# A change to a kernel

A Trainium2 kernel in raw Bass. Each change is traced through the code before it is run; then its result is given, and at the end why.

## The inputs

From the reference program:

~~~python
kernel_name = 'mk_vit_tower_d1_tok_img1024_r4_37fb39'
~~~

The reference program's inputs, by name, type and shape:

~~~text
x: float32 [64, 3, 96, 96]
L0_tok_ln1_g: float32 [768]
L0_tok_ln1_b: float32 [768]
L0_tok_W_proj: float32 [768, 256]
L0_tok_b_proj: float32 [256]
L0_tok_ln2_g: float32 [256]
L0_tok_ln2_b: float32 [256]
L0_tok_cls_token: float32 [1, 1, 256]
L0_tok_pos_emb: float32 [1, 37, 256]
L0_attn_Wd_q_w: float32 [256, 128]
L0_attn_Wd_q_b: float32 [128]
L0_attn_Wu_q_w: float32 [128, 256]
L0_attn_Wu_q_b: float32 [256]
L0_attn_Wq_r_w: float32 [128, 256]
L0_attn_Wq_r_b: float32 [256]
L0_attn_Wk_r_w: float32 [256, 256]
L0_attn_Wk_r_b: float32 [256]
L0_attn_Wd_kv_w: float32 [256, 128]
L0_attn_Wd_kv_b: float32 [128]
L0_attn_Wu_k_w: float32 [128, 256]
L0_attn_Wu_k_b: float32 [256]
L0_attn_Wu_v_w: float32 [128, 256]
L0_attn_Wu_v_b: float32 [256]
L0_attn_Wo_w: float32 [256, 256]
L0_attn_Wo_b: float32 [256]
L0_ffn_Wr: float32 [256, 8]
L0_ffn_br: float32 [8]
L0_ffn_Wi: float32 [8, 256, 1024]
L0_ffn_bi: float32 [8, 1024]
L0_ffn_Wg: float32 [8, 256, 1024]
L0_ffn_bg: float32 [8, 1024]
L0_ffn_Wo: float32 [8, 1024, 256]
L0_ffn_bo: float32 [8, 256]
L0_ffn_gamma: float32 [8, 256]
L0_ffn_beta: float32 [8, 256]
~~~

## The kernel

This version passes the check below. Parts that the changes do not touch are left out, as marked.

~~~python
import concourse.bass as bass
from concourse import mybir
from contextlib import ExitStack
IMAGES, PATCHES, TOKENS, DIM = 64, 36, 37, 256
PATCH_DIM = 768
ALL_TOKENS = IMAGES * TOKENS
PER_GROUP = 3
GROUPS = -(-IMAGES // PER_GROUP)
ROWS = PER_GROUP * TOKENS
HEADS, HEAD_DIM = 16, 16
LATENT = 128
EXPERTS, TOP, FFN = 8, 2, 1024
SLOT = 128
X_BUFFERS = 8
CODE = 5
SLOTS = (ALL_TOKENS * TOP + EXPERTS * (SLOT - 1)) // SLOT
CHUNKS = 8
CHUNK = ALL_TOKENS // CHUNKS
CHUNK_IMAGES = CHUNK // TOKENS
# ... lines 20 to 34 stand in the diff
        start += w
    return out, start
# ... lines 37 to 43 stand in the diff
    cols, const_width = constant_columns()
    whole = ExitStack()
    with whole:
        def sb(name, shape, dt=f32, ctx=whole):
            return ctx.enter_context(nc.sbuf_tensor(name, shape, dt))
        def pb(name, shape, ctx, dt=f32):
            return ctx.enter_context(nc.psum_tensor(name, shape, dt))
        def sem(name):
            return whole.enter_context(nc.semaphore(name))
        const = sb("const", [128, const_width])
        def cst(which, p=128):
# ... lines 55 to 61 stand in the diff
        early = ExitStack()
        def eb(name, shape, dt=f32):
            return sb(name, shape, dt, early)
        resid = eb("resid", [ROWS, GROUPS * DIM])
# ... lines 66 to 73 left out
        wr_sb = eb("wr_sb", [128, 2, EXPERTS])
# ... lines 75 to 77 left out
        ln2_g, ln2_b, cls_row, b_proj, b_v, b_o = (rowb[:, i * DIM:(i + 1) * DIM] for i in range(6))
        b_router = rowb[:, 6 * DIM:6 * DIM + EXPERTS]
# ... lines 80 to 87 stand in the diff
        wproj_sb = ob("wproj_sb", [128, 6, DIM])
        bias_raw = ob("bias_raw", [128, BIAS_COLS])
# ... lines 90 to 103 left out
        ln_ve = ob("ln_ve", [ROWS, 2, 3])
        ln_sd = ob("ln_sd", [ROWS, 2, 3])
# ... lines 106 to 112 stand in the diff
        rot = sb("rot", [128, 2, 3, CHUNK], f32, two)
        two.close()
# ... lines 115 to 125 left out
        inv_sum = tb("inv_sum", [ROWS, 2, HEADS])
        att = tb("att", [ROWS, 2, DIM])
# ... lines 128 to 148 stand in the diff
        def lb(name, shape, dt=f32):
            return sb(name, shape, dt, late)
# ... lines 151 to 153 left out
        wo_hl = [lb(f"wo_{p}", [128, 2 * WSZ], f32r) for p in ("hi", "lo")]
        bias_sb = lb("bias_sb", [2, 2 * WSZ], f32r)
# ... lines 156 to 162 stand in the diff
        hid = lb("hid", [128, 2, 512])
        hidT = [lb(f"hidT_{p}", [128, 2, 8, 128], f32r) for p in ("hi", "lo")]
        y_res = lb("y_res", [128, DIM])
        y_norm = lb("y_norm", [128, 2, DIM])
# ... lines 167 to 173 stand in the diff
        y_int = lb("y_int", [128, 2], i32)
# ... lines 175 to 189 stand in the diff
        def need(eng, name, n):
            if isinstance(n, int) and n <= 0:
                return
            eng.wait_ge(S[name], n)
        def need_first(eng, name, n):
            if isinstance(n, int) and n <= 0:
                return
            eng.wait_ge(S[name], n)
            eng.nop(nofuse=True)
# ... lines 199 to 207 left out
        def slot_groups(eng, group, tail):
            group(0, 0, 4)
            with eng.Fori(0, (SLOTS - 4 - tail) // X_BUFFERS) as turn:
                group(turn * X_BUFFERS + 4, 4, X_BUFFERS)
            if tail:
                group(SLOTS - tail, 4, tail)
        def live(g):
            return not isinstance(g, int) or 0 <= g < GROUPS
        def rows_of(g):
            return images_of(g) * TOKENS
# ... lines 218 to 225 left out
        def _(sp):
# ... lines 227 to 247 left out
            def out_high(q):
                need(sp, "piece_hi", q + 1)
                sp.dma_start(weight_hi[ds(q * 128, 128), :], hi_piece[:, :].bitcast(f32)).then_inc(S["hi_stored"], 16)
            def out_low(q):
                need(sp, "piece_lo", 2 * q + 2)
                sp.dma_start(weight_lo[ds(q * 128, 128), :], lo_piece[:, :].bitcast(f32)).then_inc(S["lo_stored"], 16)
            def piece_in(q):
                need(sp, "piece_lo", 2 * q)
                sp.dma_start(raw_piece[:, :], expert_weights[ds(q * 128, 128), :]).then_inc(S["piece_loaded"], 16)
            def within(pair, lo, hi):
                return not isinstance(pair, int) or lo <= pair < hi
            sp.wait_ge(S["bias_c"], 2)
            sp.dma_start(bias_parts.rearrange("t (p n) -> p t n", n=BIAS_COLS), bias_hl[:, :, :].bitcast(f32)).then_inc(S["bias_stored"], 16)
            def phase1(s, par, pair):
                if not (isinstance(s, int) and (s < 2 or s >= GROUPS)):
                    load_x(s, par)
                if par == 1:
                    if within(pair, 1, PIECES_EARLY + 1):
                        out_high(pair - 1)
                    if within(pair, 0, PIECES_EARLY):
                        piece_in(pair)
# ... lines 269 to 281 stand in the diff
                    q, late = PIECES_EARLY + pair, PIECES - PIECES_EARLY
                    if within(pair, 1, late + 1):
# ... lines 284 to 289 left out
                if live(g):
                    n = rows_of(g)
                    need(sp, "resid_done", g + 1)
                    sp.dma_start(out[ds(g * ROWS, n), :], resid[0:n, ds(g * DIM, DIM)]).then_inc(S["resid_stored"], 16)
            sweep(sp, body=phase3, **P3)
            sp.wait_ge(S["hi_stored"], 16 * PIECES)
# ... lines 296 to 301 stand in the diff
                need(sp, "up_loaded", UP_LOADS * e)
                need(sp, "down_loaded", DOWN_LOADS * e)
                need(sp, "rows5_loaded", 16 * e)
                if e >= 2:
                    if e == 2:
                        sp.wait_ge(S["plan_ready"], 1)
# ... lines 308 to 310 left out
                def load_part(j, name):
                    q = 3 * e + j
                    for dst, src in zip((wi_hl, wg_hl, wo_hl)[j], (weight_hi, weight_lo)):
                        sp.dma_start(dst[:, to].bitcast(f32), src[q * 128:(q + 1) * 128, :]).then_inc(S[name], 16)
                load_part(0, "up_loaded")
                load_part(1, "up_loaded")
                if e == 0:
                    sp.wait_ge(S["route_in"], 1)
# ... lines 319 to 323 left out
                if e >= 2:
                    sp.wait_ge(S["y_out_ready"], done + 1)
                sp.dma_start(exp_rows[:, (e % 2) * 2 * DIM:(e % 2 + 1) * 2 * DIM],
# ... lines 327 to 337 stand in the diff
            pool.tensor_tensor(bias_hl[:, 1, :], bias_raw[:, :], bias_hl[:, 0, :].bitcast(f32), ALU.subtract).then_inc(S["bias_c"], 1)
            def split_piece(pair, base, limit, half):
# ... lines 340 to 346 left out
                pool.tensor_tensor(lo_piece[:, part], raw_piece[:, part], hi_piece[:, part].bitcast(f32), ALU.subtract).then_inc(S["piece_lo"], 1)
            def phase1(s, par, pair):
                g = s - 3
                if live(g):
# ... lines 351 to 355 left out
                    pool.tensor_tensor(here, here, add_rows[0:n, :], ALU.add).then_inc(S["resid_c"], 1)
# ... lines 357 to 359 left out
            pool.wait_ge(S["rows_loaded"], 16 * (2 + PER_GROUP))
            pool.wait_ge(S["setup_c"], 4)
# ... lines 362 to 368 stand in the diff
                    need_first(pool, "scores_ps", 2 * (s - 1))
                    k_src = kT[:, 0, ds(s * ROWS, m * TOKENS)].rearrange("p (i t) -> p i t", t=TOKENS)
                    pool.tensor_tensor(
                        k_blocks[:, par, 0, 0:m * HEAD_SPAN].rearrange("p (i h t) -> p i h t", i=m, h=8),
                        k_src.unsqueeze(2).broadcast_to([128, m, 8, TOKENS]),
                        cst(C_HEAD).unsqueeze(1).unsqueeze(3).broadcast_to([128, m, 8, TOKENS]), ALU.mult).then_inc(S["keys_ready"], 1)
                    need_first(pool, "v_ps", s - 1)
                    pool.tensor_copy(lat_g[:, par, 0:m * TOKENS], latT[:, ds(s * ROWS, m * TOKENS)]).then_inc(S["keys_ready"], 1)
                if par == 1:
# ... lines 378 to 395 stand in the diff
                need_first(pool, "y_scaled_c", 2 * j + 1)
# ... lines 397 to 412 stand in the diff
            A = act.activation
            def phase1(s, par, pair):
# ... lines 415 to 425 left out
                A(ln_sd[:, par, :], ln_ve[:, par, :], ACT.Sqrt).then_inc(S["std_ready"], 1)
                g = s - 5
                if live(g):
                    n = rows_of(g)
                    need(act, "x1T_ps", g + 1)
                    A(x1T[:, :, ds(g * ROWS, n)], bank[4][:, 0:2 * ROWS].rearrange("p (k n) -> p k n", k=2)[:, :, 0:n],
                      ACT.Copy).then_inc(S["x1T_ready"], 1)
# ... lines 433 to 449 left out
            def phase3(s, par, pair):
# ... lines 451 to 471 left out
                if live(s):
                    m = images_of(s)
                    need(act, "scores_ps", 2 * (s - 1))
                    A(q_pad[:, par, :, :].rearrange("p h (i w) -> p h i w", i=PER_GROUP)[:, :, 0:m, 0:TOKENS],
                      qT[:, :, ds(s * ROWS, m * TOKENS)].rearrange("p h (i t) -> p h i t", t=TOKENS), ACT.Copy).then_inc(S["queries_ready"], 1)
                    k_src = kT[:, 1, ds(s * ROWS, m * TOKENS)].rearrange("p (i t) -> p i t", t=TOKENS)
                    blocks = k_blocks[:, par, 1, 0:m * HEAD_SPAN].rearrange("p (i h t) -> p i h t", i=m, h=8)
                    for h in range(8):
                        ins = A(blocks[:, :, h, :], k_src, ACT.Copy, scale=cst(C_HEAD)[:, h:h + 1])
                    ins.then_inc(S["keys_act_ready"], 1)
# ... lines 482 to 501 stand in the diff
                A(xsT[0][:, par, :, :], bank[7][:, 0:256].rearrange("p (k n) -> p k n", k=2), ACT.Copy).then_inc(S["xs_hi"], 1)
            def gated(j, c):
                need(act, "ug_ps", 2 * j + c + 2)
                need(act, "hid_ready", 2 * (j - 1) + c + 1)
                A(act_u[:, c, :], bank[2 * c][:, :], ACT.Gelu).then_inc(S["gelu_c"], 1)
                A(act_g[:, c, :], bank[2 * c + 1][:, :], ACT.Tanh, scale=0.5).then_inc(S["gelu_c"], 1)
            def split_hidden(j, par, c):
                need(act, "hidT_ps", 2 * j + c + 1)
                need(act, "y_ps", j)
                A(hidT[0][:, par, 4 * c:4 * c + 4, :], bank[4 + c][:, :].rearrange("p (k n) -> p k n", k=4), ACT.Copy, scale=0.5).then_inc(S["hid_hi"], 1)
            def slot(j, buf, first, last):
# ... lines 513 to 515 left out
                    split_hidden(j - 1, 1 - par, 1)
                if not last:
# ... lines 518 to 531 stand in the diff
        @block.vector
        def _(v):
            v.memset(x_in[:, :, :], 0.0).then_inc(S["setup_done"], 1)
            v.memset(ln_mv[:, :, :, :], 1.0).then_inc(S["setup_c"], 1)
            v.wait_ge(S["const_loaded"], 16)
            v.wait_ge(S["rows_loaded"], 16 * (2 + PER_GROUP))
            is_patch, is_cls = cst(C_PATCH, ROWS)[:, 0:1], cst(C_PATCH, ROWS)[:, 1:2]
            v.tensor_scalar(mul_rows[:, :], ln2_g, is_patch, None, ALU.mult).then_inc(S["setup_c"], 1)
            v.scalar_tensor_tensor(tmp_rows[:, :], ln2_b, is_patch, pos_sb[:, :], ALU.mult, ALU.add).then_inc(S["setup_c"], 1)
            v.wait_ge(S["setup_c"], 3)
            v.scalar_tensor_tensor(add_rows[:, :], cls_row, is_cls, tmp_rows[:, :], ALU.mult, ALU.add).then_inc(S["setup_c"], 1)
            def round_piece(pair, base, limit):
# ... lines 544 to 548 left out
                v.tensor_copy(hi_piece[:, :], raw_piece[:, :]).then_inc(S["piece_hi"], 1)
# ... lines 550 to 616 left out
            v.wait_ge(S["weights_loaded"], 16 * 6)
            def phase2(c, par, pair):
                for j in range(4):
# ... lines 620 to 629 left out
                    v.scalar_tensor_tensor(im(t[0]), im(ps[0]), colb[:, bcol:bcol + 1], table[0], ALU.add, ALU.mult).then_inc(S["rope_c"], 1)
                    v.scalar_tensor_tensor(im(t[1]), im(ps[1]), colb[:, bcol + 2:bcol + 3], table[1], ALU.add, ALU.mult).then_inc(S["rope_c"], 1)
                    need(v, "rope_c", tri * 4 + 1)
                    v.scalar_tensor_tensor(t[2], ps[2], colb[:, bcol + 4:bcol + 5], t[0], ALU.add, ALU.add).then_inc(S["rope_c"], 1)
                    need(v, "rope_c", tri * 4 + 3)
                    v.tensor_tensor((qT if q else kT)[:, half, ds(c * CHUNK, CHUNK)], t[2], t[1], ALU.add).then_inc(S["rope_c"], 1)
# ... lines 636 to 642 stand in the diff
            def copy_round(g, gp, r):
                n = rows_of(g)
# ... lines 645 to 701 left out
            def step(ins):
                count[0] += 1
                ins.then_inc(S["route_c"], 1)
                v.wait_ge(S["route_c"], count[0])
# ... lines 706 to 709 left out
            ins.then_inc(S["ln4_c"], 1)
            v.wait_ge(S["ln4_c"], GROUPS + 1)
            v.tensor_scalar(sc4[:, 0, :], mv4[:, :, 1], 1e-5, None, ALU.add).then_inc(S["ln4_c"], 1)
            v.wait_ge(S["sd4_ready"], 1)
            step(v.reciprocal(sc4[:, 2, :], sc4[:, 1, :]))
            step(v.tensor_tensor(sc4[:, 3, :], sc4[:, 2, :], sc4[:, 2, :], ALU.mult))
            step(v.tensor_tensor(sc4[:, 4, :], sc4[:, 3, :], sc4[:, 0, :], ALU.mult))
            step(v.tensor_scalar(sc4[:, 5, :], sc4[:, 4, :], -0.5, 1.5, ALU.mult, ALU.add))
# ... lines 718 to 732 stand in the diff
                                 bank[2][0:ROWS, 0:full].rearrange("p (g e) -> p g e", e=EXPERTS),
# ... lines 734 to 736 left out
            v.tensor_tensor(L(1), L(0), per_token(sm[0]), ALU.subtract).then_inc(S["route_in"], 1)
            v.wait_ge(S["exp4_ready"], 1)
# ... lines 739 to 742 left out
            def pick(src, best, sel, a, b):
# ... lines 744 to 747 left out
                step(v.tensor_tensor(sel, L(b), per_token(sm[3]), ALU.is_equal))
# ... lines 749 to 799 stand in the diff
                v.wait_ge(S["code_c"], i + 1)
                ahead = CODE - 2 - i
                lo, hi = max(0, -ahead), SLOTS - max(0, ahead)
                if i == 0:
                    v.tensor_copy(code[:, 0, lo:hi], smap_sum[:, lo + ahead:hi + ahead]).then_inc(S["code_c"], 1)
                else:
                    v.scalar_tensor_tensor(code[:, i, lo:hi], code[:, i - 1, lo:hi], float(EXPERTS), smap_sum[:, lo + ahead:hi + ahead],
                                           ALU.mult, ALU.add).then_inc(S["code_c"], 1)
# ... lines 808 to 814 stand in the diff
            v.memset(hid[0:2, 0, 0:128], 1.0).then_inc(S["ones_ready"], 1)
# ... lines 816 to 823 left out
            def gate(j, c):
                need(v, "gelu_c", 4 * j + 2 * c + 2)
                need(v, "hidT_ps", 2 * (j - 1) + c + 1)
                v.scalar_tensor_tensor(hid[:, c, :], act_g[:, c, :], 1.0, act_u[:, c, :], ALU.add, ALU.mult).then_inc(S["hid_ready"], 1)
# ... lines 828 to 876 left out
            def group(j, buf, count):
# ... lines 878 to 887 left out
        def _(pe):
            mm, tr = pe.matmul, pe.transpose
# ... lines 890 to 944 left out
            def phase3(s, par, pair):
# ... lines 946 to 990 left out
                if live(gb):
                    n, gp = rows_of(gb), 1 - par
                    need(pe, "v_ready", gb)
                    mm(bank[4][0:n, 0:DIM], lat_g[:, gp, 0:n], wvo_sb[:, 0, :], start=True, stop=True).then_inc(S["v_ps"], 1)
# ... lines 995 to 1008 left out
                    values_round(3)
# ... lines 1010 to 1036 stand in the diff
                need(pe, f"xs_loaded{buf}", (j - buf) * (16 // X_BUFFERS) + 16)
                need(pe, "xs_lo", j)
# ... lines 1039 to 1041 left out
            def up(j, par, c, e, w0):
# ... lines 1043 to 1046 left out
                for t, w in enumerate((wi_hl, wg_hl)):
                    dst = bank[2 * c + t][:, :]
                    mm(dst, ones2[:, :], bias_sb[:, ds(w0 + t * FFN + c * 512, 512)], start=True, stop=False)
                    for k in range(2):
                        at = ds(w0 + k * FFN + c * 512, 512)
# ... lines 1052 to 1061 left out
            def down(j, par, e):
# ... lines 1063 to 1067 left out
                for k in range(8):
                    at = ds(w0 + k * DIM, DIM)
# ... lines 1070 to 1088 left out
            def group(j, buf, count):
# ... lines 1090 to 1100 left out
def kernel(**inputs):
# ... lines 1102 to 1108 left out
    cols, width = constant_columns()
    consts = np.zeros((128, width), np.float32)
    p = np.arange(128)[:, None]
    def put(which, a):
        lo, hi = cols[which]
        consts[:, lo:hi] = np.broadcast_to(a, (128, hi - lo))
# ... lines 1115 to 1120 left out
    put(C_RANK, np.tile(EXPERTS - np.arange(EXPERTS), GROUPS)[None])
    put(C_VALID, p + ROWS * np.arange(GROUPS)[None] < ALL_TOKENS)
# ... lines 1123 to 1130 stand in the diff
    sign = np.tile(np.array([-1.0, 1.0], np.float32), half)[:, None]
    rope = np.stack([np.repeat(np.cos(angle).T, 2, axis=0), np.repeat(np.sin(angle).T, 2, axis=0) * sign]).astype(np.float32)
# ... lines 1133 to 1161 left out
    arrays = {k: np.ascontiguousarray(t) for k, t in arrays.items()}
    f32 = mybir.dt.float32
# ... lines 1164 to 1170 stand in the diff
    build(nc, **args)
    r = run(nc, [arrays], core_ids=[0])
    return r.results[0]["out"][:ALL_TOKENS].reshape(IMAGES, TOKENS, DIM)
~~~

## The check

Each version is built for the chip and then run in the instruction-level simulator with its race detector on. The run must end, and the outputs must be finite and agree with the reference within bounds. A version can fail by a data race, a semaphore race, a deadlock, NaN or inf, wrong values, a read of memory that it has not written, or a refusal by the build. The simulator fills memory that was never written with NaN and refuses most reads of bytes that still belong to an earlier tile. The race detector takes semaphore waits and drains, with what follows from them, as order. Queue order serves between TensorE's matmuls and transposes, except in the row-tile case below; on another engine it does not order a compute instruction's write after an earlier compute instruction's read, whatever the distance. It also counts as data races, when nothing orders them, two engines on one PSUM bank and 32-partition quadrant, reads included; two matmuls from different row tiles of one tiling mode into one bank and quadrant; and two Pool instructions in which different Q7 cores both read or both write the same 16 partitions, the cores being counted from each operand's start partition. A wait on an engine's compute instruction covers its earlier compute instructions. Most reads of SBUF or PSUM bytes last written under another tensor's name are refused, padding included.

## Change 1, to the kernel above

~~~diff
--- before.py
+++ after.py
@@ -20,15 +20,13 @@
 SCORE_SCALE = float(1.0 / (HEADS + 2 * LATENT) ** 0.5)
 HEAD_SPAN = TOKENS * (HEADS // 2)
 ROUND = 4
-ROW_TOKEN, ROW_WEIGHT = DIM, DIM + 1
-ROW = DIM + 1 + EXPERTS
 PIECE = 2 * FFN
 PIECES = 3 * EXPERTS
 PIECES_EARLY = 12
 BIAS_COLS = EXPERTS * (2 * FFN + DIM) // 128
-C_IDENT, C_BEFORE, C_ONES, C_HEAD, C_IMAGE, C_PATCH, C_RANK, C_VALID, C_THRESH, C_SLOTNO, C_NOT_IMAGE, C_TOKEN, C_PAD = range(13)
+C_IDENT, C_BEFORE, C_ONES, C_HEAD, C_IMAGE, C_PATCH, C_RANK, C_VALID, C_THRESH, C_SLOTNO, C_NOT_IMAGE, C_TOKEN, C_PAD, C_ROW = range(14)
 def constant_columns():
-    widths = [128, ROWS, ROWS, 8, 3, 2, GROUPS * 8, GROUPS, 8 * 19, SLOTS * 8, 3, GROUPS, 1]
+    widths = [128, ROWS, ROWS, 8, 3, 2, GROUPS * 8, GROUPS, 8 * 19, SLOTS * 8, 3, GROUPS, 1, 128]
     start, out = 0, []
     for w in widths:
         out.append((start, start + w))
@@ -37,7 +35,7 @@
 def images_of(g):
     return IMAGES - PER_GROUP * (GROUPS - 1) if isinstance(g, int) and g == GROUPS - 1 else PER_GROUP
 def build(nc, patches, consts, w_proj, rows_pack, pos, wd, wq, wk, wv_o, cols_pack, rope, w_router,
-          expert_weights, expert_bias, expert_rows, out, slots_in, bias_parts, weight_hi, weight_lo):
+          expert_weights, expert_bias, expert_rows, out, x2_rows, bias_parts, weight_hi, weight_lo):
     f32, f32r, i32 = mybir.dt.float32, mybir.dt.float32r, mybir.dt.int32
     ALU, ACT, AX = mybir.AluOpType, mybir.ActivationFunctionType, mybir.AxisListType
     ds = bass.ds
@@ -55,7 +53,8 @@
             a, b = cols[which]
             return const[0:p, a:b]
         ident = cst(C_IDENT)
-        choice_row = sb("choice_row", [ROWS, TOP, GROUPS], i32)
+        slot_token = sb("slot_token", [128, SLOTS], i32)
+        slot_weight = sb("slot_weight", [128, SLOTS])
         slot_expert = sb("slot_expert", [1, SLOTS], i32)
         tiles_done = sb("tiles_done", [1, EXPERTS], i32)
         slot_code = sb("slot_code", [1, SLOTS], i32)
@@ -80,8 +79,10 @@
         pos_sb = eb("pos_sb", [ROWS, DIM])
         ln4_stats = eb("ln4_stats", [ROWS, GROUPS, 6])
         raw_piece = eb("raw_piece", [128, PIECE])
-        hi_piece = eb("hi_piece", [128, PIECE], f32r)
-        lo_piece = eb("lo_piece", [128, PIECE], f32r)
+        no_rows = eb("no_rows", [128, DIM])
+        splitting = ExitStack()
+        hi_piece = sb("hi_piece", [128, PIECE], f32r, splitting)
+        lo_piece = sb("lo_piece", [128, PIECE], f32r, splitting)
         one = ExitStack()
         def ob(name, shape, dt=f32):
             return sb(name, shape, dt, one)
@@ -106,7 +107,6 @@
         ln_r0 = ob("ln_r0", [ROWS, 2, 3])
         ln_t = ob("ln_t", [ROWS, 2, 3, 3])
         ln_rs = ob("ln_rs", [ROWS, 2, 3])
-        fill = ob("fill", [128, 4, ROW])
         one.close()
         two = ExitStack()
         ctq = sb("ctq", [128, 2, CHUNK], f32, two)
@@ -128,21 +128,31 @@
         attT = tb("attT", [128, 2, 2, ROWS])
         att_b = tb("att_b", [ROWS, 2, DIM])
         three.close()
+        splitting.close()
         four = ExitStack()
         def fb(name, shape, dt=f32):
             return sb(name, shape, dt, four)
-        x2 = fb("x2", [ROWS, GROUPS, ROW])
-        x2T = fb("x2T", [128, 2, 2, ROWS])
+        x2T = fb("x2T", [128, 2, 4 * ROWS])
+        x2 = fb("x2", [ROWS, GROUPS, DIM])
         mv4 = fb("mv4", [ROWS, GROUPS, 2])
         sc4 = fb("sc4", [ROWS, 8, GROUPS])
         NE = GROUPS * EXPERTS
+        CHOICES = TOP * GROUPS
         lg = fb("lg", [ROWS, 16, NE])
-        small = fb("small", [ROWS, 12, GROUPS])
-        cnt = fb("cnt", [ROWS, 8, EXPERTS])
+        RUN_PAD = 16 * EXPERTS
+        running = fb("running", [ROWS, 2, RUN_PAD + NE])
+        small = fb("small", [ROWS, 9, TOP, GROUPS])
+        row_int = fb("row_int", [ROWS, 2, TOP, GROUPS], i32)
+        cnt = fb("cnt", [ROWS, 5, 4 + EXPERTS])
         over = fb("over", [ROWS, EXPERTS * 19])
         smap = fb("smap", [1, SLOTS * 8])
         smap_sum = fb("smap_sum", [1, SLOTS])
         code = fb("code", [1, CODE, SLOTS])
+        in_slot = fb("in_slot", [ROWS, CHOICES, SLOTS])
+        slot_values = fb("slot_values", [ROWS, CHOICES, 2, SLOTS])
+        PER_TURN = CHOICES // 4
+        at_row = fb("at_row", [ROWS, 2, PER_TURN, 128])
+        empty = fb("empty", [128, 2, SLOTS])
         four.close()
         early.close()
         late = ExitStack()
@@ -156,7 +166,7 @@
         ones2 = lb("ones2", [2, 128], f32r)
         bias_out = lb("bias_out", [2, 2 * DIM], f32r)
         exp_rows = lb("exp_rows", [128, 2 * 2 * DIM])
-        xs = lb("xs", [128, X_BUFFERS, ROW])
+        xs = lb("xs", [128, X_BUFFERS, DIM])
         xsT = [lb(f"xsT_{p}", [128, 2, 2, 128], f32r) for p in ("hi", "lo")]
         act_u = lb("act_u", [128, 2, 512])
         act_g = lb("act_g", [128, 2, 512])
@@ -167,7 +177,7 @@
         y_scaled = lb("y_scaled", [128, DIM])
         y_shifted = lb("y_shifted", [128, DIM])
         y_out = lb("y_out", [128, 2, DIM])
-        y_token = lb("y_token", [128, 2, 1], i32)
+        x_token = lb("x_token", [128, X_BUFFERS, 1], i32)
         y_st = lb("y_st", [128, 6])
         y_mv = lb("y_mv", [128, 2])
         y_sc = lb("y_sc", [128, 12])
@@ -175,15 +185,15 @@
         late.close()
         bank = [pb(f"bank{i}", [128, 512], whole) for i in range(8)]
         S = {n: sem(n) for n in (
-            "const_loaded wproj_loaded rows_loaded weights_loaded piece_loaded piece_hi piece_lo hi_stored lo_stored fill_ready x_loaded0 x_loaded1 setup_done setup_c "
+            "const_loaded wproj_loaded rows_loaded weights_loaded piece_loaded piece_hi piece_lo hi_stored lo_stored zeroed x_loaded0 x_loaded1 setup_done setup_c "
             "ln1_c ln2_c ln3_c ln_c std_ready x_norm_ready xT_ps x_affT_ready z_ps z_norm_ready resid_c "
             "x1_ready x1T_ps x1T_ready "
             "lat_ps lat_ready rope_ps rope_c "
             "attn_zero keys_ready keys_act_ready queries_ready scores_ps v_ps v_ready max_c p_wide_ready "
             "pT_ps pT_act pT_dve pv_ps att_c attT_ps attT_ready proj_ps resid_done "
-            "ln4_c x2_ready x2T_ps x2T_ready logits_ps sd4_ready route_c route_ps route_in exp4_ready "
-            "bias_loaded bias_c bias_stored filled resid_stored "
-            "scattered plan_ready code_c "
+            "ln4_c x2_ready x2T_ps x2T_ready logits_ps sd4_ready route_c totals_ps earlier_ps route_in exp4_ready "
+            "bias_loaded bias_c bias_stored pad_stored resid_stored "
+            "x2_stored rank_c in_slot_c weights_in tokens_in at_row_c slots_ps slot_table_c plan_ready code_c token_c "
             "up_loaded down_loaded rows5_loaded ones_ready added "
             "" + " ".join(f"xs_loaded{i}" for i in range(X_BUFFERS)) + " xsT_ps xs_hi xs_lo ug_ps gelu_c hid_ready hidT_ps hid_hi hid_lo y_ps y_c y_norm_ready y_scaled_c y_out_ready ").split()}
         block = whole.enter_context(nc.Block())
@@ -269,13 +279,9 @@
                 elif within(pair, 2, PIECES_EARLY + 2):
                     out_low(pair - 2)
             sweep(sp, body=phase1, **P1)
-            sp.wait_ge(S["fill_ready"], 2)
-            per = 128 * 4
-            for i in range(SLOTS // 4):
-                sp.dma_start(slots_in[i * per:(i + 1) * per, :].rearrange("(s p) d -> p s d", p=128),
-                             fill[:, :, :]).then_inc(S["filled"], 16)
-            sp.dma_start(out[ALL_TOKENS:ALL_TOKENS + 128, :], fill[:, 0, 0:DIM]).then_inc(S["filled"], 16)
-            sp.wait_ge(S["filled"], 16 * (SLOTS // 4 + 1))
+            sp.wait_ge(S["zeroed"], 1)
+            sp.dma_start(out[ALL_TOKENS:ALL_TOKENS + 128, :], no_rows[:, :]).then_inc(S["pad_stored"], 16)
+            sp.dma_start(x2_rows[ALL_TOKENS:ALL_TOKENS + 128, :], no_rows[:, :]).then_inc(S["pad_stored"], 16)
             sp.wait_ge(S["bias_stored"], 16)
             def phase3(s, par, pair):
                 if par == 0:
@@ -296,6 +302,10 @@
             sp.wait_ge(S["lo_stored"], 16 * PIECES)
             sp.wait_ge(S["resid_stored"], 16 * GROUPS)
             sp.wait_ge(S["x2_ready"], GROUPS)
+            full, rest = ROWS * (GROUPS - 1), rows_of(GROUPS - 1)
+            sp.dma_start(x2_rows[0:full, :].rearrange("(g p) d -> p g d", p=ROWS), x2[:, 0:GROUPS - 1, :]).then_inc(S["x2_stored"], 16)
+            sp.dma_start(x2_rows[full:full + rest, :], x2[0:rest, GROUPS - 1, :]).then_inc(S["x2_stored"], 16)
+            sp.wait_ge(S["pad_stored"], 32)
             bias_up = bias_parts[:, 0:2 * EXPERTS * FFN].rearrange("t (w e n) -> t w e n", w=2, e=EXPERTS)
             bias_down = bias_parts[:, 2 * EXPERTS * FFN:].rearrange("t (e n) -> t e n", e=EXPERTS)
             for e in range(EXPERTS):
@@ -327,11 +337,7 @@
                              expert_rows[e, :].partition_broadcast(128)).then_inc(S["rows5_loaded"], 16)
         @block.gpsimd
         def _(pool):
-            pool.memset(fill[:, :, :], 0.0).then_inc(S["fill_ready"], 1)
-            pool.wait_ge(S["fill_ready"], 1)
-            pool.wait_ge(S["const_loaded"], 16)
-            pool.tensor_copy(fill[:, :, ROW_TOKEN:ROW_TOKEN + 1].bitcast(i32),
-                             cst(C_PAD).unsqueeze(1).broadcast_to([128, 4, 1])).then_inc(S["fill_ready"], 1)
+            pool.memset(no_rows[:, :], 0.0).then_inc(S["zeroed"], 1)
             pool.wait_ge(S["bias_loaded"], 16)
             pool.tensor_copy(bias_hl[:, 0, :], bias_raw[:, :]).then_inc(S["bias_c"], 1)
             pool.wait_ge(S["bias_c"], 1)
@@ -362,7 +368,6 @@
             sweep(pool, body=phase1, **P1)
             pool.wait_ge(S["rope_c"], 4 * 4 * CHUNKS)
             pool.wait_ge(S["lat_ready"], 2 * CHUNKS)
-            pool.wait_ge(S["filled"], 16 * (SLOTS // 4 + 1))
             def phase3(s, par, pair):
                 if live(s):
                     m = images_of(s)
@@ -378,18 +383,26 @@
                     for half in range(2):
                         split_piece(pair, PIECES_EARLY, PIECES, half)
             sweep(pool, body=phase3, **P3)
+            pool.wait_ge(S["in_slot_c"], 1)
+            pool.tensor_tensor(slot_values[:, :, 1, :], in_slot[:, :, :], small[:, 6, :, :].rearrange("p c g -> p (c g)").unsqueeze(2).broadcast_to(
+                [ROWS, CHOICES, SLOTS]), ALU.mult).then_inc(S["weights_in"], 1)
             pool.wait_ge(S["plan_ready"], 1)
-            for g in range(GROUPS):
-                n = rows_of(g)
-                for c in range(TOP):
-                    pool.indirect_dma_start(out=slots_in, out_offset=bass.IndirectOffsetOnAxis(ap=choice_row[0:n, c, g:g + 1], axis=0),
-                                            in_=x2[0:n, g, :], in_offset=None).then_inc(S["scattered"], 16)
+            pool.wait_ge(S["x2_stored"], 32)
+            pool.wait_ge(S["pad_stored"], 32)
             pool.wait_ge(S["resid_stored"], 16 * GROUPS)
             pool.sem_inc(S["y_out_ready"], 1)
+            def gather(j, buf):
+                pool.tensor_copy(x_token[:, buf, :], slot_token[:, ds(j, 1)]).then_inc(S["token_c"], 1)
+                need_first(pool, "token_c", j + 1)
+                pool.indirect_dma_start(out=xs[:, buf, :], out_offset=None, in_=x2_rows,
+                                        in_offset=bass.IndirectOffsetOnAxis(ap=x_token[:, buf, :], axis=0)).then_inc(S[f"xs_loaded{buf}"], 16)
             def add_slot(j, buf):
                 par = buf % 2
                 e = pool.value_load(slot_expert[0:1, ds(j, 1)], min_val=0, max_val=EXPERTS - 1)
                 row = (e % 2) * (2 * DIM)
+                if not (isinstance(j, int) and j + 4 >= SLOTS):
+                    need_first(pool, "added", 16 * (j - 3))
+                    gather(j + 4, (buf + 4) % X_BUFFERS)
                 need_first(pool, "rows5_loaded", e * 16 + 16)
                 need_first(pool, "y_norm_ready", j + 1)
                 pool.tensor_tensor(y_scaled[:, :], y_norm[:, par, :], exp_rows[:, ds(row, DIM)], ALU.mult).then_inc(S["y_scaled_c"], 1)
@@ -397,16 +410,17 @@
                 pool.tensor_tensor(y_shifted[:, :], y_scaled[:, :], exp_rows[:, ds(row + DIM, DIM)], ALU.add).then_inc(S["y_scaled_c"], 1)
                 need_first(pool, "y_scaled_c", 2 * j + 2)
                 need_first(pool, "added", 16 * j)
-                pool.tensor_copy(y_token[:, par, :], xs[:, buf, ROW_TOKEN:ROW_TOKEN + 1].bitcast(i32))
-                pool.tensor_tensor(y_out[:, par, :], y_shifted[:, :], xs[:, buf, ds(e + ROW_WEIGHT, 1)].broadcast_to([128, DIM]),
+                pool.tensor_tensor(y_out[:, par, :], y_shifted[:, :], slot_weight[:, ds(j, 1)].broadcast_to([128, DIM]),
                                    ALU.mult).then_inc(S["y_out_ready"], 1)
                 need_first(pool, "y_out_ready", j + 2)
-                pool.indirect_dma_start(out=out, out_offset=bass.IndirectOffsetOnAxis(ap=y_token[:, par, :], axis=0),
+                pool.indirect_dma_start(out=out, out_offset=bass.IndirectOffsetOnAxis(ap=x_token[:, buf, :], axis=0),
                                         in_=y_out[:, par, :], in_offset=None, compute_op=ALU.add).then_inc(S["added"], 16)
             def group(j, buf, count):
                 for k in range(count):
                     add_slot(j + k, (buf + k) % X_BUFFERS)
-            slot_groups(pool, group, tail=0)
+            for j in range(4):
+                gather(j, j)
+            slot_groups(pool, group, tail=8)
             pool.wait_ge(S["added"], 16 * SLOTS)
         @block.scalar
         def _(act):
@@ -482,20 +496,22 @@
             sweep(act, body=phase3, **P3)
             act.wait_ge(S["ln4_c"], GROUPS + 2)
             A(sc4[:, 1, :], sc4[:, 0, :], ACT.Sqrt).then_inc(S["sd4_ready"], 1)
-            for g in range(GROUPS):
-                n = rows_of(g)
-                need(act, "x2T_ps", g + 1)
-                need(act, "logits_ps", g - 1)
-                A(x2T[:, g % 2, :, 0:n], bank[g % 2][:, 0:2 * ROWS].rearrange("p (k n) -> p k n", k=2)[:, :, 0:n], ACT.Copy).then_inc(S["x2T_ready"], 1)
+            for pair in range(GROUPS // 2):
+                need(act, "x2T_ps", pair + 1)
+                need(act, "logits_ps", pair - 1)
+                n = rows_of(2 * pair + 1)
+                width = 2 * ROWS + n if n < ROWS else 4 * ROWS
+                ins = A(x2T[:, pair % 2, 0:width], bank[pair % 2][:, 0:width], ACT.Copy)
+                if n < ROWS:
+                    ins = A(x2T[:, pair % 2, 3 * ROWS:3 * ROWS + n], bank[pair % 2][:, 3 * ROWS:3 * ROWS + n], ACT.Copy)
+                ins.then_inc(S["x2T_ready"], 1)
             act.wait_ge(S["route_in"], 1)
             A(lg[:, 2, :], lg[:, 1, :], ACT.Exp).then_inc(S["exp4_ready"], 1)
-            act.wait_ge(S["scattered"], 16 * 2 * GROUPS)
+            act.wait_ge(S["x2_stored"], 32)
             act.wait_ge(S["hi_stored"], 16 * PIECES)
             act.wait_ge(S["lo_stored"], 16 * PIECES)
             act.wait_ge(S["resid_stored"], 16 * GROUPS)
             act.wait_ge(S["plan_ready"], 1)
-            def load_slot(j, buf):
-                act.dma_start(xs[:, buf, :], slots_in[ds(j * SLOT, SLOT), :]).then_inc(S[f"xs_loaded{buf}"], 16)
             def split_x(j, par):
                 need(act, "xsT_ps", j + 1)
                 need(act, "ug_ps", 2 * (j - 1) + 1)
@@ -518,14 +534,9 @@
                     split_x(j + 1, 1 - par)
                 gated(j, 1)
                 split_hidden(j, par, 0)
-                if not (isinstance(j, int) and j + 4 >= SLOTS):
-                    need(act, "y_out_ready", j - 2)
-                    load_slot(j + 4, (buf + 4) % X_BUFFERS)
             def group(j, buf, count):
                 for k in range(count):
                     slot(j + k, (buf + k) % X_BUFFERS, isinstance(j, int) and j + k == 0, isinstance(j, int) and j + k + 1 == SLOTS)
-            for j in range(4):
-                load_slot(j, j)
             split_x(0, 0)
             slot_groups(act, group, tail=8)
             split_hidden(SLOTS - 1, (SLOTS - 1) % 2, 1)
@@ -636,7 +647,6 @@
             sweep(v, body=phase2, **P2)
             v.wait_ge(S["rope_c"], 4 * 4 * CHUNKS)
             v.wait_ge(S["rope_ps"], 4 * CHUNKS)
-            v.wait_ge(S["filled"], 16 * (SLOTS // 4 + 1))
             v.memset(q_pad[:, :, :, :], 0.0).then_inc(S["attn_zero"], 1)
             v.memset(v_one[:, :, :, :], 1.0).then_inc(S["attn_zero"], 1)
             v.wait_ge(S["attn_zero"], 2)
@@ -718,15 +728,20 @@
             step(v.tensor_tensor(sc4[:, 6, :], sc4[:, 2, :], sc4[:, 5, :], ALU.mult))
             for g in range(GROUPS):
                 n = rows_of(g)
-                v.tensor_scalar(x2[0:n, g, 0:DIM], resid[0:n, g * DIM:(g + 1) * DIM], mv4[0:n, g, 0:1], sc4[0:n, 6, g:g + 1],
+                v.tensor_scalar(x2[0:n, g, :], resid[0:n, g * DIM:(g + 1) * DIM], mv4[0:n, g, 0:1], sc4[0:n, 6, g:g + 1],
                                 ALU.subtract, ALU.mult).then_inc(S["x2_ready"], 1)
             def L(i, n=ROWS):
                 return lg[0:n, i, :].rearrange("p (g e) -> p g e", e=EXPERTS)
             def per_token(x):
                 return x.unsqueeze(2).broadcast_to([ROWS, GROUPS, EXPERTS])
-            sm = [small[:, i, :] for i in range(12)]
+            sm = [small[:, 0, 0, :], small[:, 0, 1, :], small[:, 1, 0, :], small[:, 1, 1, :], small[:, 2, 0, :], small[:, 2, 1, :],
+                  small[:, 3, 0, :], small[:, 3, 1, :]]
+            choice_weight, valid_weight, choice_pos, choice_slot, choice_at = (small[:, i, :, :] for i in (5, 6, 4, 7, 8))
+            v.memset(running[:, :, 0:RUN_PAD], 0.0).then_inc(S["rank_c"], 1)
+            v.memset(cnt[:, :, 0:4], 0.0).then_inc(S["rank_c"], 1)
+            v.wait_ge(S["rank_c"], 2)
             step(v.memset(lg[:, 0, :], 0.0))
-            v.wait_ge(S["logits_ps"], GROUPS)
+            v.wait_ge(S["logits_ps"], GROUPS // 2)
             full = (GROUPS - 1) * EXPERTS
             rest = rows_of(GROUPS - 1)
             step(v.tensor_tensor(lg[:, 0, 0:full].rearrange("p (g e) -> p g e", e=EXPERTS),
@@ -749,51 +764,69 @@
             pick(L(3), sm[4], L(6), 4, 5)
             step(v.scalar_tensor_tensor(L(7), L(6), -2.0, L(3), ALU.mult, ALU.add))
             pick(L(7), sm[5], L(8), 4, 5)
+            step(v.tensor_tensor(L(9), L(6), L(8), ALU.add))
+            v.tensor_tensor(L(10), L(9), per_token(cst(C_VALID, ROWS)), ALU.mult).then_inc(S["route_in"], 1)
             step(v.tensor_tensor(sm[6], sm[4], sm[5], ALU.add))
             step(v.reciprocal(sm[7], sm[6]))
-            step(v.tensor_tensor(sm[10], sm[4], sm[7], ALU.mult))
-            step(v.tensor_tensor(sm[11], sm[5], sm[7], ALU.mult))
-            step(v.tensor_tensor(L(9), L(6), L(8), ALU.add))
-            v.tensor_tensor(L(10), L(9), per_token(cst(C_VALID, ROWS)), ALU.mult).then_inc(S["route_in"], 1)
-            step(v.tensor_tensor(L(4), L(6), per_token(sm[10]), ALU.mult))
-            step(v.tensor_tensor(L(5), L(8), per_token(sm[11]), ALU.mult))
-            step(v.tensor_tensor(x2[:, :, ROW_WEIGHT:ROW], L(4), L(5), ALU.add))
-            step(v.tensor_copy(x2[:, :, ROW_TOKEN:ROW_TOKEN + 1].bitcast(i32), cst(C_TOKEN, ROWS).unsqueeze(2)))
-            v.wait_ge(S["route_ps"], 1)
-            NEh = NE
-            step(v.tensor_copy(lg[:, 11, :], bank[3][0:ROWS, 0:NEh]))
-            step(v.tensor_copy(lg[:, 12, :], bank[4][0:ROWS, 0:NEh]))
-            src, dst, shift = 12, 13, 1
+            v.tensor_tensor(choice_weight[:, 0, :], sm[4], sm[7], ALU.mult)
+            step(v.tensor_tensor(choice_weight[:, 1, :], sm[5], sm[7], ALU.mult))
+            step(v.tensor_tensor(valid_weight, choice_weight, cst(C_VALID, ROWS).unsqueeze(1).broadcast_to([ROWS, TOP, GROUPS]), ALU.mult))
+            v.wait_ge(S["totals_ps"], 1)
+            step(v.tensor_copy(running[:, 0, RUN_PAD:], bank[4][0:ROWS, 0:NE]))
+            src, shift = 0, 1
             while shift < GROUPS:
-                w = shift * EXPERTS
-                step(v.tensor_copy(lg[:, dst, 0:w], lg[:, src, 0:w]))
-                step(v.tensor_tensor(lg[:, dst, w:], lg[:, src, w:], lg[:, src, 0:NE - w], ALU.add))
-                src, dst, shift = dst, src, shift * 2
-            step(v.tensor_tensor(lg[:, 14, EXPERTS:], lg[:, 11, EXPERTS:], lg[:, src, 0:NE - EXPERTS], ALU.add))
-            step(v.tensor_copy(lg[:, 14, 0:EXPERTS], lg[:, 11, 0:EXPERTS]))
-            total = lg[:, src, NE - EXPERTS:NE]
+                w = RUN_PAD - shift * EXPERTS
+                step(v.tensor_tensor(running[:, 1 - src, RUN_PAD:], running[:, src, RUN_PAD:], running[:, src, w:w + NE], ALU.add))
+                src, shift = 1 - src, shift * 2
+            v.wait_ge(S["earlier_ps"], 1)
+            w = RUN_PAD - EXPERTS
+            step(v.tensor_tensor(lg[:, 14, :], bank[3][0:ROWS, 0:NE], running[:, src, w:w + NE], ALU.add))
+            total = running[:, src, RUN_PAD + NE - EXPERTS:]
             over_v = over[:, :].rearrange("p (e t) -> p e t", e=EXPERTS)
             step(v.tensor_tensor(over_v, total.unsqueeze(2).broadcast_to([ROWS, EXPERTS, 19]),
                                  cst(C_THRESH, ROWS).rearrange("p (e t) -> p e t", e=EXPERTS), ALU.is_gt))
-            step(v.tensor_reduce(cnt[:, 0, :], over_v, AX.X, ALU.add))
-            a, b = 0, 1
+            step(v.tensor_reduce(cnt[:, 0, 4:], over_v, AX.X, ALU.add))
+            a = 0
             for shift in (1, 2, 4):
-                step(v.tensor_copy(cnt[:, b, 0:shift], cnt[:, a, 0:shift]))
-                step(v.tensor_tensor(cnt[:, b, shift:], cnt[:, a, shift:], cnt[:, a, 0:EXPERTS - shift], ALU.add))
-                a, b = b, b + 1
-            step(v.memset(cnt[:, 6, :], 0.0))
-            step(v.tensor_scalar(cnt[:, 6, 1:], cnt[:, a, 0:EXPERTS - 1], float(SLOT), None, ALU.mult))
-            step(v.tensor_tensor(L(15), L(14), cnt[:, 6, :].unsqueeze(1).broadcast_to([ROWS, GROUPS, EXPERTS]), ALU.add))
-            for c, sel in enumerate((6, 8)):
-                step(v.tensor_tensor(L(4), L(15), L(sel), ALU.mult))
-                step(v.tensor_reduce(sm[8 + c], L(4), AX.X, ALU.add))
-                step(v.tensor_copy(choice_row[:, c, :], sm[8 + c]))
+                step(v.tensor_tensor(cnt[:, a + 1, 4:], cnt[:, a, 4:], cnt[:, a, 4 - shift:4 - shift + EXPERTS], ALU.add))
+                a += 1
+            tiles = cnt[:, a, 4:]
+            step(v.tensor_scalar(cnt[:, 4, 4:], cnt[:, a, 3:3 + EXPERTS], float(SLOT), None, ALU.mult))
+            step(v.tensor_tensor(L(15), L(14), cnt[:, 4, 4:].unsqueeze(1).broadcast_to([ROWS, GROUPS, EXPERTS]), ALU.add))
+            v.tensor_tensor(L(4), L(15), L(6), ALU.mult)
+            step(v.tensor_tensor(L(5), L(15), L(8), ALU.mult))
+            v.tensor_reduce(choice_pos[:, 0, :], L(4), AX.X, ALU.add)
+            step(v.tensor_reduce(choice_pos[:, 1, :], L(5), AX.X, ALU.add))
+            step(v.tensor_copy(row_int[:, 0, :, :], choice_pos))
+            step(v.tensor_scalar(row_int[:, 1, :, :], row_int[:, 0, :, :], 7, None, ALU.logical_shift_right))
+            step(v.tensor_copy(choice_slot, row_int[:, 1, :, :]))
+            flat = "p c g -> p (c g)"
+            v.scalar_tensor_tensor(choice_at, choice_slot, -float(SLOT), choice_pos, ALU.mult, ALU.add).then_inc(S["rank_c"], 1)
+            v.wait_ge(S["rank_c"], 3)
+            v.tensor_tensor(in_slot[:, :, :], cst(C_SLOTNO, ROWS).rearrange("p (j e) -> p e j", e=8)[:, 0:1, :].broadcast_to([ROWS, CHOICES, SLOTS]),
+                            choice_slot.rearrange(flat).unsqueeze(2).broadcast_to([ROWS, CHOICES, SLOTS]), ALU.is_equal).then_inc(S["in_slot_c"], 1)
+            v.wait_ge(S["in_slot_c"], 1)
+            v.tensor_tensor(slot_values[:, :, 0, :].rearrange("p (c g) j -> p c g j", c=TOP), in_slot[:, :, :].rearrange("p (c g) j -> p c g j", c=TOP),
+                            cst(C_TOKEN, ROWS).unsqueeze(1).unsqueeze(3).broadcast_to([ROWS, TOP, GROUPS, SLOTS]), ALU.mult).then_inc(S["tokens_in"], 1)
+            for turn in range(4):
+                need(v, "slots_ps", turn - 1)
+                v.tensor_tensor(at_row[:, turn % 2, :, :], cst(C_ROW, ROWS).unsqueeze(1).broadcast_to([ROWS, PER_TURN, 128]),
+                                choice_at.rearrange(flat)[:, turn * PER_TURN:(turn + 1) * PER_TURN].unsqueeze(2).broadcast_to([ROWS, PER_TURN, 128]),
+                                ALU.is_equal).then_inc(S["at_row_c"], 1)
             step(v.tensor_tensor(smap[0:1, :].rearrange("p (j e) -> p j e", e=8),
                                  cst(C_SLOTNO, 1).rearrange("p (j e) -> p j e", e=8),
-                                 cnt[0:1, a, :].unsqueeze(1).broadcast_to([1, SLOTS, 8]), ALU.is_ge))
+                                 tiles[0:1, :].unsqueeze(1).broadcast_to([1, SLOTS, 8]), ALU.is_ge))
             step(v.tensor_reduce(smap_sum[0:1, :], smap[0:1, :].rearrange("p (j e) -> p j e", e=8)[:, :, 0:7], AX.X, ALU.add))
             step(v.tensor_copy(slot_expert[0:1, :], smap_sum[0:1, :]))
-            step(v.tensor_copy(tiles_done[0:1, :], cnt[0:1, a, :]))
+            step(v.tensor_copy(tiles_done[0:1, :], tiles[0:1, :]))
+            v.wait_ge(S["slots_ps"], 4)
+            v.tensor_copy(slot_weight[:, :], bank[5][:, SLOTS:2 * SLOTS]).then_inc(S["slot_table_c"], 1)
+            v.tensor_scalar(empty[:, 0, :], bank[5][:, 0:SLOTS], 0.0, cst(C_PAD), ALU.is_equal, ALU.mult).then_inc(S["slot_table_c"], 1)
+            v.wait_ge(S["slot_table_c"], 2)
+            v.scalar_tensor_tensor(empty[:, 1, :], bank[5][:, 0:SLOTS], -1.0, empty[:, 0, :], ALU.add, ALU.add).then_inc(S["slot_table_c"], 1)
+            v.wait_ge(S["slot_table_c"], 3)
+            v.tensor_copy(slot_token[:, :], empty[:, 1, :]).then_inc(S["slot_table_c"], 1)
+            v.wait_ge(S["slot_table_c"], 4)
             v.engine_nop().then_inc(S["plan_ready"], 1)
             v.memset(code[:, :, :], 0.0).then_inc(S["code_c"], 1)
             for i in range(CODE):
@@ -808,7 +841,8 @@
             v.tensor_scalar(code[:, CODE - 1, 0:1], code[:, CODE - 2, 0:1], float(EXPERTS), None, ALU.mult).then_inc(S["code_c"], 1)
             v.wait_ge(S["code_c"], CODE + 2)
             v.tensor_copy(slot_code[:, :], code[:, CODE - 1, :]).then_inc(S["code_c"], 1)
-            v.wait_ge(S["scattered"], 16 * 2 * GROUPS)
+            v.wait_ge(S["x2_stored"], 32)
+            v.wait_ge(S["code_c"], CODE + 3)
             v.wait_ge(S["hi_stored"], 16 * PIECES)
             v.wait_ge(S["lo_stored"], 16 * PIECES)
             v.wait_ge(S["resid_stored"], 16 * GROUPS)
@@ -1010,27 +1044,42 @@
             sweep(pe, body=phase3, **P3)
             pe.wait_ge(S["att_c"], GROUPS)
             pe.wait_ge(S["resid_done"], GROUPS)
-            for g in range(GROUPS + 1):
-                if g < GROUPS:
-                    n = rows_of(g)
-                    need(pe, "x2_ready", g + 1)
-                    need(pe, "x2T_ready", g - 1)
-                    for k in range(2):
-                        ins = tr(bank[g % 2][:, k * ROWS:k * ROWS + n], x2[0:n, g, k * 128:(k + 1) * 128], ident[0:n, 0:n])
+            PAIRS = GROUPS // 2
+            for pair in range(PAIRS + 1):
+                if pair < PAIRS:
+                    need(pe, "x2_ready", 2 * pair + 2)
+                    need(pe, "x2T_ready", pair - 1)
+                    for i in range(2):
+                        g = 2 * pair + i
+                        n = rows_of(g)
+                        for k in range(2):
+                            at = (2 * i + k) * ROWS
+                            ins = tr(bank[pair % 2][:, at:at + n], x2[0:n, g, k * 128:(k + 1) * 128], ident[0:n, 0:n])
                     ins.then_inc(S["x2T_ps"], 1)
-                if g >= 1:
-                    h = g - 1
-                    n = rows_of(h)
-                    need(pe, "x2T_ready", h + 1)
-                    for k in range(2):
-                        ins = mm(bank[2][0:n, h * EXPERTS:(h + 1) * EXPERTS], x2T[:, h % 2, k, 0:n], wr_sb[:, k, :], start=(k == 0), stop=(k == 1))
+                if pair >= 1:
+                    need(pe, "x2T_ready", pair)
+                    for i in range(2):
+                        g = 2 * (pair - 1) + i
+                        n = rows_of(g)
+                        for k in range(2):
+                            at = (2 * i + k) * ROWS
+                            ins = mm(bank[2][0:n, g * EXPERTS:(g + 1) * EXPERTS], x2T[:, (pair - 1) % 2, at:at + n], wr_sb[:, k, :],
+                                     start=(k == 0), stop=(k == 1))
                     ins.then_inc(S["logits_ps"], 1)
             pe.wait_ge(S["route_in"], 2)
-            mm(bank[3][0:ROWS, 0:NE], cst(C_BEFORE, ROWS), lg[:, 10, :], start=True, stop=True)
-            mm(bank[4][0:ROWS, 0:NE], cst(C_ONES, ROWS), lg[:, 10, :], start=True, stop=True).then_inc(S["route_ps"], 1)
+            mm(bank[4][0:ROWS, 0:NE], cst(C_ONES, ROWS), lg[:, 10, :], start=True, stop=True).then_inc(S["totals_ps"], 1)
+            mm(bank[3][0:ROWS, 0:NE], cst(C_BEFORE, ROWS), lg[:, 10, :], start=True, stop=True).then_inc(S["earlier_ps"], 1)
+            pe.wait_ge(S["tokens_in"], 1)
+            pe.wait_ge(S["weights_in"], 1)
+            for turn in range(4):
+                pe.wait_ge(S["at_row_c"], turn + 1)
+                for i in range(PER_TURN):
+                    choice = turn * PER_TURN + i
+                    ins = mm(bank[5][:, 0:2 * SLOTS], at_row[:, turn % 2, i, :], slot_values[:, choice, :, :].rearrange("p t j -> p (t j)"),
+                             start=(choice == 0), stop=(choice == CHOICES - 1))
+                ins.then_inc(S["slots_ps"], 1)
             pe.sem_inc(S["ug_ps"], 1)
             pe.sem_inc(S["y_ps"], 1)
-            pe.wait_ge(S["plan_ready"], 1)
             pe.wait_ge(S["ones_ready"], 2)
             pe.wait_ge(S["code_c"], CODE + 3)
             def turn_x(j, buf):
@@ -1123,8 +1172,10 @@
     put(C_THRESH, np.tile(SLOT * np.arange(19), EXPERTS)[None])
     put(C_SLOTNO, np.repeat(np.arange(SLOTS), 8)[None])
     put(C_NOT_IMAGE, np.where(p // TOKENS == np.arange(3)[None], 0.0, -1e30))
-    put(C_TOKEN, p + ROWS * np.arange(GROUPS)[None])
-    put(C_PAD, p + ALL_TOKENS)
+    number = p + ROWS * np.arange(GROUPS)[None]
+    put(C_TOKEN, np.where(number < ALL_TOKENS, number + 1, 0))
+    put(C_PAD, p + ALL_TOKENS + 1)
+    put(C_ROW, np.arange(128)[None])
     half = DIM // 2
     theta = (np.float32(10000.0) ** (np.float32(-2.0) * np.arange(half, dtype=np.float32))).astype(np.float32) / np.float32(half)
     angle = (np.arange(TOKENS, dtype=np.float32)[:, None] * theta[None, :].astype(np.float32)).astype(np.float32)
@@ -1164,7 +1215,7 @@
     nc = bacc.Bacc("TRN2", target_bir_lowering=False, num_devices=1)
     args = {k: nc.dram_tensor(k, t.shape, f32, kind="ExternalInput").ap() for k, t in arrays.items()}
     args["out"] = nc.dram_tensor("out", (ALL_TOKENS + 128, DIM), f32, kind="ExternalOutput").ap()
-    args["slots_in"] = nc.dram_tensor("slots_in", (SLOTS * SLOT, ROW), f32, kind="Internal").ap()
+    args["x2_rows"] = nc.dram_tensor("x2_rows", (ALL_TOKENS + 128, DIM), f32, kind="Internal").ap()
     for part in ("weight_hi", "weight_lo"):
         args[part] = nc.dram_tensor(part, (PIECES * 128, PIECE), f32, kind="Internal").ap()
     args["bias_parts"] = nc.dram_tensor("bias_parts", (2, 128 * BIAS_COLS), f32, kind="Internal").ap()
~~~

### Trace

1. Hunks in order.
- Constants: `ROW` names go, `C_ROW` (width 128) arrives, `slots_in` becomes `x2_rows`.
- `choice_row` becomes `slot_token`, `slot_weight`.
- `hi_piece`, `lo_piece` leave `early` for a new stack `splitting`; `no_rows` is added to `early`; `fill` leaves `one`.
- `splitting.close()` comes before `four`. In `four`, `x2T` is now first, then `x2`; `running`, `row_int`, `in_slot`, `slot_values`, `at_row`, `empty` are new.
- Late: `xs` narrower, `x_token` replaces `y_token`.
- Semaphores: `zeroed`, `pad_stored`, `x2_stored`, `rank_c`, `in_slot_c`, `weights_in`, `tokens_in`, `at_row_c`, `slots_ps`, `slot_table_c`, `token_c`, `totals_ps`, `earlier_ps`.
- SP: the fill stores go; two pad stores and two x2 stores come.
- Pool: a multiply for weights, `gather`, `slot_groups(tail=8)`.
- ACT: x2T copies in pairs, `load_slot` gone.
- Vector: wait on `filled` gone, new ranking and slot table.
- PE: pairs of groups, 44 slot matmuls into bank 5.
- Host: `C_TOKEN`, `C_PAD`, `C_ROW`, `x2_rows`.

2. Numbers. ALL_TOKENS = 2368, GROUPS = 22, ROWS = 111, last group 1 image = 37 rows. SLOTS = (4736 + 1016)//128 = 44. CHOICES = 44, PER_TURN = 11, NE = 176. Bank 4 columns 0:444 hold a pair of x2T transposes in 512; bank 5 uses 88. Both fit one bank.

3. Are values of the slot table sound? `C_TOKEN` is number + 1, or 0 for the 74 absent rows. A slot row with no choice gives sum 0, so `empty[0]` = p + 2369 and `empty[1]` = 0 - 1 + p + 2369 = p + 2368, a pad row of both `out` and `x2_rows`. A filled one gives token + 1 - 1. Absent rows carry weight 0 through `valid_weight` and token 0. The values are right.

4. Ranking. With RUN_PAD = 128, shift 1,2,4,8,16 reads `running` from 120, 112, 96, 64, 0; the largest shift uses the zero pad exactly. Five steps end at src = 1; both halves' pads are zeroed by one memset. `cnt` pads of 4 serve shifts 1, 2, 4; a ends at 3, and row 4 is the scaled one, reading 3:11, whose first element is a zero pad. Each step's reader waits through `route_c`; `v.tensor_tensor(L(4)...)` without its own increment is covered by the following step's. The shift of `row_int` by 7 is int32 in and out, raw bits, exact.

5. `sm` order: `small[:, 2, 0/1]` are sm[4], sm[5]; index 4 of `small` is `choice_pos`, 5 weights, 6 valid weights. No overlap. Pool reads index 6 after `in_slot_c` 1, which the Vector raises after the step that wrote it.

6. Matmul side. At turn 0 and 1 `need(v, "slots_ps", turn - 1)` is skipped or 0; turn 2 waits 1, turn 3 waits 2: `at_row` halves are reused only after the matmuls read them. PE waits `at_row_c` turn+1, `tokens_in`, `weights_in`. One start at choice 0 and one stop at 43 make one group in bank 5. Vector reads bank 5 after `slots_ps` 4. Ordered.

7. x2T pairs: pair 10 has groups 20 and 21; ACT copies 0:259, then 333:370. The columns between are neither transposed nor read. PE reads at 222:259 and 333:370. Covered. `x2T_ready` pair - 1 protects the bank half.

8. Gather. `gather(j+4)` waits `added` 16(j-3), so slot j-4, same buffer of 8, has finished its scatter with `x_token`. Slots 0..3 are gathered up front; j = 0..3 need n <= 0 for the wait, and buffers 4..7 are fresh. Tail: j = 36..43 are ints, and j+4 >= 44 stops from 40. `(44-4-8)/8` = 4 turns exactly. `token_c` is j + 1 in order. Closed by the `added` wait.

9. Now the placement. The stacks are nested: `early`, then `splitting`, then `one`, `two`, `three` each closed, then `splitting.close()`, then `four`. So `four` starts at the address of `hi_piece`. `hi_piece` takes 2048*4 = 8192 bytes (0..8192 from that base), `lo_piece` 8192..16384. `x2T` takes 2*444*4 = 3552 bytes, `x2` 22*256*4 = 22528 bytes, so 3552..26080. Before the change both pieces sat in `early`, which remained open, so `x2` never shared bytes with them.

10. Who still uses the pieces when `x2` is written? Piece 23 is the last: Vector writes `hi_piece`, Pool writes `lo_piece` (`piece_lo` up to 48), SP then issues `out_high(23)` and `out_low(23)`, DMAs that read these buffers and end with `hi_stored` and `lo_stored` reaching 384. These are issued near the end of the phase 3 sweep, since `within(pair, 1, late + 1)` with late = 12 puts an out at pair 12.

11. What must Vector wait for before `v.tensor_scalar(x2[0:n, g, :], ...)`? The write needs `hi_stored` 384 and `lo_stored` 384. Its printed waits before that are `ln4_c` GROUPS+1, `sd4_ready` 1 and `route_c`. `sd4_ready` comes from ACT after `ln4_c` GROUPS+2, with no printed store wait before it. Vector's own `v.wait_ge(S["hi_stored"], 16 * PIECES)` stands only after the `code` work, far later.

12. Could another chain carry it? SP waits `hi_stored` and `lo_stored` after its sweep, then `x2_ready` GROUPS; that is SP waiting for Vector, and SP signals Vector nothing there. Reuse of the pieces by earlier rounds could show stores of piece 22 done, never piece 23. The Trainium skill's DMA page makes a DMA's completion semaphore, at its full count, the ordering an author has. Lines 645-701 and 706-709 are left out; they are unchanged, and in the old layout nothing there had reason to wait for the stores of piece 23, as the later waits before the `late` buffers suggest.

13. So `x2` groups 0..4 (3552..8192) meet the store of `hi_piece`, and groups 4..12 the store of `lo_piece`. The write is unordered with the DMA's read. Pool's last write of `lo_piece` by `split_piece` is likewise without a printed order before Vector's `x2` writes. If the bytes were really hit, `weight_lo` would also be corrupt.

14. A second place: SP issues the `x2_stored` DMAs reading `x2` and then `load_part(0, ...)` without waiting `x2_stored`. The weight buffers fill the first 98304 bytes of `late`. Whether they reach the lowered `x2` depends on sizes in lines 66-73, not printed, so this stays open.

15. Remaining: `no_rows` is written by Pool, `zeroed` awaited by SP. Its bytes are reused only by `late`, and SP waits `pad_stored` 32 before its loads. The removed `filled` waits guarded `fill`, which no longer exists.

16. Forecast: arithmetic, counts and PSUM use come out sound. The fault met first should be Vector's write of `x2` over `hi_piece`/`lo_piece` while the last piece stores are unordered with it, a data race. The remaining doubt is an unseen wait in the left-out Vector lines.

Verdict before the run: it fails with a data race (chance of passing: 27 in 100).

### Result

The version read memory that it had not written, or went out of bounds.

~~~text
RuntimeError: Attempt to read data for sbuf tensor lo_piece (id: 30) accessed memory that's potentially conflicting with
  - x2 (line 46, 
~~~

## Trying a fix

Steps 9 to 13 found it: `x2` overlays `lo_piece` (id 30), whose only printed reader is the `out_low` DMA. The message, cut after `line 46, `, names both. Vector needs both 384 store counts. Step 14's overlap, if it exists, likely needs SP to await `x2_stored`.

~~~diff
--- before.py
+++ after.py
@@ -307,4 +307,5 @@
             sp.dma_start(x2_rows[full:full + rest, :], x2[0:rest, GROUPS - 1, :]).then_inc(S["x2_stored"], 16)
             sp.wait_ge(S["pad_stored"], 32)
+            sp.wait_ge(S["x2_stored"], 32)
             bias_up = bias_parts[:, 0:2 * EXPERTS * FFN].rearrange("t (w e n) -> t w e n", w=2, e=EXPERTS)
             bias_down = bias_parts[:, 2 * EXPERTS * FFN:].rearrange("t (e n) -> t e n", e=EXPERTS)
@@ -727,4 +728,6 @@
             step(v.tensor_scalar(sc4[:, 5, :], sc4[:, 4, :], -0.5, 1.5, ALU.mult, ALU.add))
             step(v.tensor_tensor(sc4[:, 6, :], sc4[:, 2, :], sc4[:, 5, :], ALU.mult))
+            v.wait_ge(S["hi_stored"], 16 * PIECES)
+            v.wait_ge(S["lo_stored"], 16 * PIECES)
             for g in range(GROUPS):
                 n = rows_of(g)
~~~

Both piece stores finish before Vector writes `x2`; `x2T` follows through `x2_ready`. The stores depend on nothing Vector does afterwards, so no cycle forms. SP's added wait follows its own two stores and also ends safely before loads into `late`. No space changes. The remaining risk is another overlap in the shifted `four`, since `mv4` and `sc4` now cover other phase 3 tensors whose sizes are left out. Chance of passing: 80 in 100.

The patched version passed the check.

The pass bears out the unfinished piece stores. Vector's two waits cure that fault, though the version was not run on a chip. They give up the overlap of the `x2` writes with the last stores. SP's wait for `x2_stored` rests on sizes in left-out lines, as "likely" concedes. It was not tested alone, so it is not proven needed, and it holds back the first weight loads.

## Why change 1 failed

By the check's own rule, most reads of bytes last written under another tensor's name are refused, as this one was. Before the change no wait was needed: both pieces lay in `early`, still open when `four` was placed. Once bytes are shared, the full completion count orders the reuse, as the Trainium skill's DMA page gives it.

A chip would be exposed too (not run): `x2` values could be stored into `weight_lo`.

The trace in hindsight. Steps 9 to 13 reached the true overlap, and their byte ranges recount correctly. The error is in step 16 and the verdict, which turned it into "a data race"; step 13 is right that the write and the DMA's read are unordered. Step 2 also names a wrong bank: the x2T transposes go to `bank[pair % 2]`, banks 0 and 1, while bank 4 takes the totals in `0:NE`. That slip changes nothing here, since 444 columns fit either bank.

It was assumed that an unordered pair would be reported as a race. The trace never asked how the check reports a store that comes second, although step 10 places the last stores near the end of the phase 3 sweep. In that order the stated check refuses the read for its stale name. Which order a run takes was less certain.

Step 14's doubt, the weight loads issued before any wait for `x2_stored`, is not reported by the failing run.

To carry over. When a buffer's scope is closed earlier so that its bytes can be reused, find the first writer of each new tensor over them, and what orders that write after every last access of the old buffer, by engines and DMAs alike. For a DMA, a wait on its full completion count gives that order, made by the writer or by an engine whose later signal the writer awaits. If the old read can come second, expect a refusal for stale ownership as well as a race.
